# A change to a kernel

A Trainium2 kernel in raw Bass. Each change is traced through the code before it is run; then its result is given, and at the end why.

## The inputs

From the reference program:

~~~python
kernel_name = 'mk_early_fusion_d1_tok_img4096_r4_01d379'
~~~

The reference program's inputs, by name, type and shape:

~~~text
x: float32 [4, 128, 64, 2]
txt: float32 [4, 512, 1024]
L0_tok_log_dt: float32 [128]
L0_tok_B: float32 [128, 64, 2]
L0_tok_inv_A_real: float32 [128, 64]
L0_tok_A_imag: float32 [128, 64]
L0_attn_W_in: float32 [4096, 1024]
L0_attn_conv_w: float32 [2048, 4]
L0_attn_conv_b: float32 [2048]
L0_attn_Wx: float32 [96, 2048]
L0_attn_dt_ln_w: float32 [64]
L0_attn_b_ln_w: float32 [16]
L0_attn_c_ln_w: float32 [16]
L0_attn_Wdt: float32 [2048, 64]
L0_attn_dt_bias: float32 [2048]
L0_attn_A: float32 [2048, 16]
L0_attn_D_param: float32 [2048]
L0_attn_W_out: float32 [1024, 2048]
L0_ffn_A_w: float32 [512, 1024]
L0_ffn_B_w: float32 [1024, 512]
L0_ffn_Wq_w: float32 [16, 1024]
L0_ffn_keys: float32 [64, 16]
~~~

## The kernel

This version passes the check below. Parts that the changes do not touch are left out, as marked.

~~~python
import numpy as np
from contextlib import ExitStack
import concourse.bass as bass
from concourse import mybir
P = 128
F32 = mybir.dt.float32
F32R = mybir.dt.float32r
ALU = mybir.AluOpType
ACT = mybir.ActivationFunctionType
AX = mybir.AxisListType.X
B = 4
HS, NS = 128, 64
L = 1024
KC = L // P
TOK = 640
TT = TOK // P
HALF = TOK // 2
D = 2048
DC = D // P
N = 16
R = 64
RBC = R + 2 * N
TAPS = 4
E = 64
RANK = 8
RD = 16
BN = E * RANK
MC = BN // P
NA, NB1, NB2 = 16, 8, 8
NV = NA + NB1 + NB2
TWO_PI_HI = 6.28125
TWO_PI_MID = 0.0019350051879882812
TWO_PI_LO = 2 * np.pi - TWO_PI_HI - TWO_PI_MID
ROUND = 1.5 * 2.0 ** 23
PI_MAX = 3.1415925
LN_EPS = 1e-5
RMS_EPS = 1e-6
def tokens_part(nc, a, sem):
    with ExitStack() as ctx:
        sb = lambda name, shape: ctx.enter_context(nc.sbuf_tensor(name, shape, F32))
# ... lines 41 to 56 left out
        ps = [ctx.enter_context(nc.psum_tensor(f"t_ps{g}", [P, 8, 64], F32)) for g in range(8)]
        ld, dv, ac, mm, ev, st = (sem(f"t_{x}") for x in ("ld", "dv", "ac", "mm", "ev", "st"))
        marks = {}
        block = ctx.enter_context(nc.Block())
# ... lines 61 to 64 left out
        def over_v(x, n):
            return x.unsqueeze(2).broadcast_to([P, HS, n])
        @block.sync
        def _(sp):
            n = 0
            for half in range(2):
                rows = slice(64 * half, 64 * half + 64)
                for dst, src in ((aim, a["aimT"]), (iar, a["iarT"]), (br, a["brT"]), (bi, a["biT"])):
                    sp.dma_start(dst[rows, :], src).then_inc(ld, 16)
                sp.dma_start(cr[rows, :, :], a["crT"]).then_inc(ld, 16)
                sp.dma_start(ci[rows, :, :], a["ciT"]).then_inc(ld, 16)
                n += 6
            sp.dma_start(ldt[:, :], a["log_dt"].partition_broadcast(P)).then_inc(ld, 16)
            sp.dma_start(cst[:, :], a["cst"]).then_inc(ld, 16)
            assert n + 2 == 14
            sp.wait_ge(ev, 8)
            for hh in range(2):
                for c in range(B):
                    p0 = 64 * hh + NA * c
                    dst = a["h_all"][c, 64 * hh:64 * hh + 64, :].rearrange("h (a b) -> a h b", a=NA)
                    sp.dma_start(dst, kout[p0:p0 + NA, :, :]).then_inc(st, 16)
            for c in range(B):
                sp.dma_start(a["h_all"][c, P:TOK, :], a["txt"][c]).then_inc(st, 16)
            sp.wait_ge(st, 16 * 12)
        count = [0]
        marks_mag = 4
        marks_arg = (11, 18)
        @block.scalar
        def _(act):
            act.wait_ge(ld, 16 * 14)
            act.activation(small["dt"][:], ldt[:], ACT.Exp).then_inc(ac, 1)
            act.activation(small["are"][:], iar[:], ACT.Exp).then_inc(ac, 1)
            act.wait_ge(dv, marks_mag)
            act.activation(mag[:], mag[:], ACT.Exp).then_inc(ac, 1)
            for x, (t, m) in enumerate(((own, marks_arg[0]), (swp, marks_arg[1]))):
                act.wait_ge(dv, m)
                act.activation(t[:], t[:], ACT.Sin).then_inc(ac, 1)
        @block.vector
        def _(dve):
            def link(ins):
                count[0] += 1
                ins.then_inc(dv, 1)
                dve.wait_ge(dv, count[0])
# ... lines 108 to 187 left out
        def _(pe):
            pe.wait_ge(dv, marks["w"])
            for g in range(8):
                for x in range(8):
                    for hh in range(2):
                        h = 64 * hh + 8 * g + x
                        last = pe.matmul(ps[g][64 * hh:64 * hh + 64, x, :], w[:, h, :], e2[:, h, :],
                                         start=True, stop=True)
                last.then_inc(mm, 1)
CREDIT = 8
DMA = 16
RING_A, RING_U, RING_C = 4, 2, 3
SHARE = 4
def done(count):
    return count + CREDIT
def stored(count):
    return DMA * count + DMA
def over_chunks(eng, body):
    with eng.Fori(0, DC // 2 - 1) as c2:
        for place in range(2):
            body(2 * c2 + place, place, c2, False)
    for place in range(2):
        body(DC - 2 + place, place, DC // 2 - 1, place == 1)
def newton_step(dve, v, r, t, eps, counter, at):
    dve.scalar_tensor_tensor(out=t, in0=v, scalar=eps, in1=r, op0=ALU.add, op1=ALU.mult).then_inc(counter, 1)
    dve.wait_ge(counter, done(at + 1))
    dve.tensor_tensor(t, t, r, ALU.mult).then_inc(counter, 1)
    dve.wait_ge(counter, done(at + 2))
    dve.tensor_scalar(t, t, -0.5, 1.5, ALU.mult, ALU.add).then_inc(counter, 1)
    dve.wait_ge(counter, done(at + 3))
    dve.tensor_tensor(r, r, t, ALU.mult).then_inc(counter, 1)
    dve.wait_ge(counter, done(at + 4))
def row(t, i):
    return t[bass.ds(i, 1)].squeeze(0)
def mixer_part(nc, a, sem):
    with ExitStack() as ctx:
        sb = lambda name, shape: ctx.enter_context(nc.sbuf_tensor(name, shape, F32))
        pair = lambda name: [sem(f"{name}{x}") for x in range(2)]
        b_bc, c_bc = sb("b_bc", [P, N, TOK]), sb("c_bc", [P, N, TOK])
        xnT = sb("xnT", [P, 2, KC, TOK])
        decay = sb("decay", [P, RING_A, TOK])
        drive = sb("drive", [P, RING_U, TOK])
        prod = sb("prod", [P, RING_C, TOK])
        u_new = sb("u_new", [P, TOK])
        raw = sb("raw", [P, TAPS - 1 + TOK])
        u_y = sb("u_y", [P, 2, TOK])
        delta = sb("delta", [P, 2, TOK])
        du = sb("du", [P, 2, TOK])
# ... lines 236 to 241 left out
        w_x = sb("w_x_sb", [P, DC * RBC])
        a_par = sb("a_par", [P, DC * N])
        conv_w = sb("conv_w_sb", [P, DC * TAPS])
        vec = sb("vec", [P, 3 * DC])
        conv_b, dt_bias, d_par = (vec[:, DC * x:DC * x + DC] for x in range(3))
        ln_w = sb("ln_w", [P, RBC])
        ident = sb("ident_sb", [P, P])
        h_t = sb("h_t", [P, 2, L])
        stats = sb("stats", [P, 2, 2, 6])
        mv = sb("mv", [P, 4])
        carrier = sb("ln_carrier", [P, 1])
        ssm = sb("ssm", [P, TT, RBC])
        ssm_ms = sb("ssm_ms", [P, 3, TT])
        ssm_r = sb("ssm_r", [P, 3, TT])
# ... lines 256 to 259 left out
        bank_pair = lambda name: ctx.enter_context(nc.psum_tensor(name, [P, 2, 512], F32))
        y_ps, g0, state_ps = bank_pair("y_ps"), bank_pair("g0"), bank_pair("state_ps")
        STATES = 3
        states = state_ps[:].rearrange("p x t -> p (x t)")[:, 0:STATES * HALF].rearrange("p (s t) -> p s t", t=HALF)
        g1 = ctx.enter_context(nc.psum_tensor("g1", [P, 512], F32))
        ssm_ps = ctx.enter_context(nc.psum_tensor("ssm_ps", [P, 512], F32))
        h_first = b_bc[:].rearrange("p n t -> p (n t)")
        xn_out = decay[:].rearrange("p a t -> p (a t)")
        id_ld, cst_ld, ht_ld, bc_st = sem("id_ld"), sem("cst_ld"), pair("ht_ld"), sem("bc_st")
        h0_ld = [sem(f"h0_ld{t}") for t in range(TT)]
        xn_st, xn_ld = pair("xn_st"), sem("xn_ld")
        wu_ld, wg_ld, wdt_ld, uy_ld = pair("wu_ld"), pair("wg_ld"), pair("wdt_ld"), pair("uy_ld")
        bc_ld = [sem(f"bc_ld{g}") for g in range(4)]
        u_st, y_st = sem("u_st"), sem("y_st")
        names = ("setup ln_bn ln_stat ln_root ln_newton ln_xn ln_tr ln_cp u_mm u_raw u_tap u_conv u_sig u_act wx_mm "
                 "rms_dve rms_root ssm_tr ssm_cp dl_mm dl_act dl_add du_ok g_mm g_act g_sig "
                 "exp_ok drive_ok drive_own scan_ok prod_ok sum_ok y_half y_gate y_ok ln_carried").split()
        counters = [sem(n) for n in names]
        (setup, ln_bn, ln_stat, ln_root, ln_newton, ln_xn, ln_tr, ln_cp, u_mm, u_raw, u_tap, u_conv, u_sig, u_act, wx_mm,
         rms_dve, rms_root, ssm_tr, ssm_cp, dl_mm, dl_act, dl_add, du_ok, g_mm, g_act, g_sig,
         exp_ok, drive_ok, drive_own, scan_ok, prod_ok, sum_ok, y_half, y_gate, y_ok, ln_carried) = counters
        with nc.Block() as credits:
            @credits.gpsimd
            def _(pool):
                for s in counters:
                    pool.sem_inc(s, CREDIT)
                for s in (u_st, y_st, *xn_st):
                    pool.sem_inc(s, DMA)
        block = ctx.enter_context(nc.Block())
        v2 = lambda t: t.rearrange("p (x t) -> p x t", x=2)
        hv = lambda t: t[:, :, 0:HALF]
        half = lambda x: slice(HALF * x, HALF * x + HALF)
        RMS_STEPS = 14
        first_banks = (g0, y_ps)
        def h_at(k, place):
            return h_first[:, L * k:L * k + L] if place is None else h_t[:, place]
        def over_first(eng, body):
            with eng.Fori(0, DC // 2 - 2) as c2:
                for place in range(2):
                    body(2 * c2 + place, place, c2, True)
            for c in range(DC - 4, DC):
                body(c, c % 2, c // 2, c + TT < B * TT)
        def pool_drives(i, n):
            return (N - N // SHARE) * i + n + 1 - (n + 1) // SHARE
        def own_drives(i, n):
            return N // SHARE * i + (n + 1) // SHARE
        @block.sync
        def _(sp):
            sp.dma_start(ident[:], a["ident"]).then_inc(id_ld, DMA)
            for t in range(TT):
                sp.dma_start(h_at(t, None), row(a["h_rows"], t)).then_inc(h0_ld[t], DMA)
            def load_wu(c, place, j):
                sp.wait_ge(u_mm, done(j - 1))
                sp.dma_start(w_u[:, place], row(a["w_u"], c)).then_inc(wu_ld[place], DMA)
            def load_slot(c, place, i):
                sp.wait_ge(dl_mm, done(i - 1))
                sp.dma_start(w_dt[:, place], row(a["w_dt"], c)).then_inc(wdt_ld[place], DMA)
                sp.wait_ge(g_mm, done(2 * i - 2))
                sp.dma_start(w_g[:, place], row(a["w_g"], c)).then_inc(wg_ld[place], DMA)
                sp.wait_ge(y_st, stored(i - 1))
                sp.dma_start(u_y[:, place], row(a["u_scr"], i)).then_inc(uy_ld[place], DMA)
            def store_u(j):
                sp.wait_ge(u_act, done(j + 1))
                sp.dma_start(row(a["u_scr"], j), u_new[:]).then_inc(u_st, DMA)
            def store_y(b, c, place, i):
                sp.wait_ge(y_ok, done(i + 1))
                dst = a["y_scr"][TT * b:TT * b + TT, :, bass.ds(c, 1), :].squeeze(2).rearrange("t p k -> p t k")
                sp.dma_start(dst, u_y[:, place].rearrange("p (t k) -> p t k", t=TT)).then_inc(y_st, DMA)
            def broadcast_bc(b):
                sp.wait_ge(ssm_cp, done(2 * (b + 1)))
                sp.dma_start(a["bc_scr"][b], ssmT[R:RBC, :]).then_inc(bc_st, DMA)
                sp.wait_ge(bc_st, DMA * (b + 1))
                for g in range(4):
                    lo, hi = 4 * g, 4 * g + 4
                    k = N * (DC * b - 1) + hi
                    if b:
                        sp.wait_ge(drive_ok, done(pool_drives(DC * b - 1, hi - 1)))
                        sp.wait_ge(prod_ok, done(2 * k))
                    sp.dma_start(b_bc[:, lo:hi, :], a["bc_scr"][b, lo:hi, :].partition_broadcast(P)).then_inc(bc_ld[g], DMA)
                    sp.dma_start(c_bc[:, lo:hi, :],
                                 a["bc_scr"][b, N + lo:N + hi, :].partition_broadcast(P)).then_inc(bc_ld[g], DMA)
            def load_xn(b):
                for t in range(TT):
                    sp.dma_start(xnT[:, b % 2, :, P * t:P * t + P], a["xn_scr"][TT * b + t]).then_inc(xn_ld, DMA)
            load_wu(0, 0, 0)
            for dst, src in ((conv_w[:], a["conv_w"]), (conv_b, a["conv_b"]), (w_x[:], a["w_x"]), (a_par[:], a["A"]),
                             (dt_bias, a["dt_bias"]), (d_par, a["D"])):
                sp.dma_start(dst, src).then_inc(cst_ld, DMA)
            for x, name in enumerate(("dt_ln", "b_ln", "c_ln")):
                lo, hi = (0, R, R + N, RBC)[x:x + 2]
                sp.dma_start(ln_w[:, lo:hi], a[name].partition_broadcast(P)).then_inc(cst_ld, DMA)
            load_wu(1, 1, 1)
            with sp.Fori(0, DC // 2 - 1) as c2:
                for place in range(2):
                    c = 2 * c2 + place
                    load_wu(c + 2, place, c + 2)
                    store_u(c)
            for c in range(DC - 2, DC):
                store_u(c)
            sp.wait_ge(u_st, stored(DC))
            load_slot(0, 0, 0)
            load_wu(0, 0, DC)
            sp.wait_ge(xn_st[0], stored((B * TT - TT) // 2))
            sp.wait_ge(xn_st[1], stored((B * TT - TT + 1) // 2))
            load_xn(1)
            broadcast_bc(0)
            for b in range(B):
                ahead = b + 1 < B
                def slot(c, place, c2, last, b=b, ahead=ahead):
                    i = c + DC * b
                    if not last:
                        load_slot(c + 1, 1 - place, i + 1)
                        if ahead:
                            load_wu(c + 1, 1 - place, i + DC + 1)
                    if ahead:
                        store_u(i + DC)
                    if ahead and last:
                        sp.wait_ge(u_st, stored(DC * (b + 2)))
                        load_slot(0, 0, DC * (b + 1))
                        if b + 2 < B:
                            load_wu(0, 0, DC * (b + 2))
                            sp.wait_ge(g_mm, done(2 * DC * (b + 1)))
                            load_xn(b + 2)
                        broadcast_bc(b + 1)
                    store_y(b, c, place, i)
                over_chunks(sp, slot)
            sp.wait_ge(y_st, stored(DC * B))
        @block.scalar
        def _(act):
            def load_h(k, place):
                act.dma_start(h_t[:, place], row(a["h_rows"], k)).then_inc(ht_ld[place], DMA)
            def root(k):
                act.wait_ge(ln_stat, done(k + 1))
                act.activation(mv[:, 3:4], mv[:, 1:2], ACT.Ln, bias=consts[:, 0:1]).then_inc(ln_root, 1)
                act.wait_ge(ln_root, done(2 * k + 1))
                act.activation(mv[:, 2:3], mv[:, 3:4], ACT.Exp, scale=-0.5).then_inc(ln_root, 1)
            def norm_out(k, place, uses):
                act.wait_ge(ln_tr, done(k + 1))
                act.wait_ge(xn_st[place], stored(uses))
                act.copy(xn_out[:, L * place:L * place + L].rearrange("p (x k) -> p x k", x=2), state_ps[:]).then_inc(ln_cp, 1)
                act.wait_ge(ln_cp, done(k + 1))
                act.dma_start(row(a["xn_scr"], k), xn_out[:, L * place:L * place + L].rearrange("p (k t) -> p k t", t=P)
                              ).then_inc(xn_st[place], DMA)
            def u_out(c, j, bank):
                act.wait_ge(u_mm, done(j + 1))
                act.wait_ge(u_act, done(j))
                act.copy(v2(raw[:, TAPS - 1:]), hv(bank)).then_inc(u_raw, 1)
                act.wait_ge(wx_mm, done(j))
                act.wait_ge(u_st, stored(j))
                act.activation(v2(u_new[:]), hv(bank), ACT.Identity, bias=conv_b[:, bass.ds(c, 1)],
                               scale=conv_w[:, bass.ds(c * TAPS + TAPS - 1, 1)]).then_inc(u_tap, 1)
            def sigmoid(t, x, counter, at):
                act.activation(t, x, ACT.Exp, scale=-1.0).then_inc(counter, 1)
                act.wait_ge(counter, done(at + 1))
                act.activation(t, t, ACT.Ln, bias=consts[:, 2:3]).then_inc(counter, 1)
                act.wait_ge(counter, done(at + 2))
                act.activation(t, t, ACT.Exp, scale=-1.0).then_inc(counter, 1)
            def u_sigmoid(j):
                act.wait_ge(u_conv, done(3 * j + 3))
                sigmoid(raw[:, TAPS - 1:], u_new[:], u_sig, 3 * j)
            def softplus(step, c, place, i, y_used):
                bias = dt_bias[:, bass.ds(c, 1)]
                if step == 0:
                    act.wait_ge(dl_mm, done(i + 1))
                    act.wait_ge(du_ok, done(i - 1))
                    act.wait_ge(dl_add, done(i))
                    act.wait_ge(y_ok, done(y_used))
                    act.activation(v2(delta[:, place]), hv(g0), ACT.Relu, bias=bias).then_inc(dl_act, 1)
                    act.activation(v2(sp_tmp[:]), hv(g0), ACT.Abs, bias=bias).then_inc(dl_act, 1)
                elif step == 1:
                    act.wait_ge(dl_act, done(4 * i + 2))
                    act.activation(sp_tmp[:], sp_tmp[:], ACT.Exp, scale=-1.0).then_inc(dl_act, 1)
                else:
                    act.wait_ge(dl_act, done(4 * i + 3))
                    act.activation(sp_tmp[:], sp_tmp[:], ACT.Ln, bias=consts[:, 2:3]).then_inc(dl_act, 1)
            def gate(x, i):
                act.wait_ge(g_mm, done(2 * i + x + 1))
                act.wait_ge(y_ok, done(i))
                act.copy(s_gate[:, half(x)], g1[:, 0:HALF]).then_inc(g_act, 1)
            def gate_sigmoid(i, steps):
                act.wait_ge(g_act, done(2 * i + 2))
                act.wait_ge(dl_add, done(steps))
                sigmoid(sp_tmp[:], s_gate[:], g_sig, 3 * i)
            def ssm_root(b):
                act.wait_ge(rms_dve, done(RMS_STEPS * b + 6))
                act.activation(ssm_t[:], ssm_ms[:], ACT.Ln, bias=consts[:, 1:2]).then_inc(rms_root, 1)
                act.wait_ge(rms_root, done(2 * b + 1))
                act.activation(ssm_r[:], ssm_t[:], ACT.Exp, scale=-0.5).then_inc(rms_root, 1)
            def ssm_out(b):
                act.wait_ge(ssm_tr, done(b + 1))
                act.copy(ssmT[:, 0:4 * P], g0[0:RBC, 0, :]).then_inc(ssm_cp, 1)
                act.copy(ssmT[:, 4 * P:], g0[0:RBC, 1, 0:P]).then_inc(ssm_cp, 1)
            act.preload_act_table_set("natural_log_exp_and_others")
            act.wait_ge(setup, done(7))
# ... lines 454 to 456 left out
            for t in range(TT):
                if t + 1 < TT:
                    root(t + 1)
                act.wait_ge(ln_tr, done(t + 1))
                act.copy(xnT[:, 0, :, P * t:P * t + P],
                         first_banks[t % 2][:].rearrange("p x (k t) -> p (x k) t", t=P)).then_inc(ln_cp, 1)
            act.wait_ge(cst_ld, DMA * 9)
            def first(c, place, c2, norm):
                k = c + TT
                u_out(c, c, first_banks[place])
                if norm:
                    root(k)
                u_sigmoid(c)
                if norm:
                    norm_out(k, 1 - place, c2)
                    if not isinstance(c, int) or k + 2 < B * TT:
                        load_h(k + 2, 1 - place)
            over_first(act, first)
            for s in range(2):
                act.wait_ge(xn_st[s], stored((B * TT - TT + s) // 2))
            ssm_root(0)
            ssm_out(0)
            for b in range(B):
# ... lines 480 to 482 left out
                def slot(c, place, c2, last, b=b, ahead=ahead):
                    i = c + DC * b
                    finish = ahead and last
                    for n in range(N):
                        k = N * i + n
                        if n == 0:
                            act.wait_ge(dl_add, done(i + 1))
                        act.wait_ge(scan_ok, done(2 * (k - RING_A + 1)))
                        act.activation(decay[:, n % RING_A], delta[:, place], ACT.Exp,
                                       scale=a_par[:, bass.ds(c * N + n, 1)]).then_inc(exp_ok, 1)
                        if n == (6 if finish else 8) and ahead:
                            u_out(c, i + DC, g0)
                        if n == (9 if finish else 13):
                            gate(0, i)
                        if 12 <= n < 15 and not last:
                            softplus(n - 12, c + 1, 1 - place, i + 1, i)
                        if n == (11 if finish else 15) and ahead:
                            u_sigmoid(i + DC)
                        if n == 15 and finish:
                            ssm_root(b + 1)
                    gate(1, i)
                    gate_sigmoid(i, i + 1 if last else i + 2)
                    if finish:
                        ssm_out(b + 1)
                over_chunks(act, slot)
        @block.gpsimd
        def _(pool):
            def silu(j):
                pool.wait_ge(u_sig, done(3 * j + 3))
                pool.tensor_tensor(u_new[:], u_new[:], raw[:, TAPS - 1:], ALU.mult).then_inc(u_act, 1)
            with pool.Fori(0, DC) as c:
                silu(c)
            for b in range(B):
                ahead = b + 1 < B
                def slot(c, place, c2, last, b=b, ahead=ahead):
                    i = c + DC * b
                    finish = ahead and last
                    for n in range(N):
                        k = N * i + n
                        if n == 0:
                            pool.wait_ge(du_ok, done(i + 1))
                        if n % 4 == 0:
                            pool.wait_ge(bc_ld[n // 4], 2 * DMA * (b + 1))
                        if n == 12 and finish:
                            silu(i + DC)
                        if n % SHARE == SHARE - 1:
                            continue
                        pool.wait_ge(scan_ok, done(2 * (k - RING_U + 1)))
                        pool.tensor_tensor(drive[:, n % RING_U], du[:, place], b_bc[:, n], ALU.mult).then_inc(drive_ok, 1)
                    if ahead and not last:
                        silu(i + DC)
                over_chunks(pool, slot)
        @block.vector
        def _(dve):
            def moments(k, place):
                for x in range(2):
                    dve.bn_stats(stats[:, 0 if place is None else place, x],
                                 h_at(k, place)[:, 512 * x:512 * x + 512]).then_inc(ln_bn, 1)
                dve.wait_ge(ln_bn, done(2 * k + 2))
                dve.wait_ge(ln_xn, done(k))
                dve.tensor_copy(carrier[:], stats[:, 0, 0, 0:1]).then_inc(ln_carried, 1)
                dve.bn_aggr(mv[:, 0:2], stats[:, 0 if place is None else place].rearrange("p x s -> p (x s)")).then_inc(ln_stat, 1)
            def normalize(k, place):
                dve.wait_ge(ln_root, done(2 * k + 2))
                newton_step(dve, mv[:, 1:2], mv[:, 2:3], mv[:, 3:4], LN_EPS, ln_newton, 4 * k)
                dve.tensor_scalar(h_at(k, place), h_at(k, place), mv[:, 0:1], mv[:, 2:3],
                                  ALU.subtract, ALU.mult).then_inc(ln_xn, 1)
            def conv(s, c, j):
                if s == 0:
                    dve.wait_ge(u_raw, done(j + 1))
                    dve.wait_ge(u_tap, done(j + 1))
                else:
                    dve.wait_ge(u_conv, done(3 * j + s))
                lo = TAPS - 2 - s
                dve.scalar_tensor_tensor(out=u_new[:], in0=raw[:, lo:lo + TOK],
                                         scalar=conv_w[:, bass.ds(c * TAPS + TAPS - 2 - s, 1)], in1=u_new[:],
                                         op0=ALU.mult, op1=ALU.add).then_inc(u_conv, 1)
            def step_size(place, i, uses):
                dve.wait_ge(dl_act, done(4 * i + 4))
                dve.tensor_tensor(delta[:, place], delta[:, place], sp_tmp[:], ALU.add).then_inc(dl_add, 1)
                dve.wait_ge(dl_add, done(i + 1))
                dve.wait_ge(uy_ld[place], DMA * uses)
                dve.tensor_tensor(du[:, place], delta[:, place], u_y[:, place], ALU.mult).then_inc(du_ok, 1)
            parts = ((0, R), (R, R + N), (R + N, RBC))
            def ssm_squares(b):
                at = RMS_STEPS * b
                dve.wait_ge(wx_mm, done(DC * (b + 1)))
                dve.tensor_copy(ssm[:].rearrange("p t r -> p (t r)"), ssm_ps[:, 0:TT * RBC]).then_inc(rms_dve, 1)
                dve.wait_ge(rms_dve, done(at + 1))
                dve.wait_ge(ln_tr, done(TT * B))
                sq = h_t[:, 0, 0:TT * RBC].rearrange("p (t r) -> p t r", r=RBC)
                dve.tensor_tensor(sq, ssm[:], ssm[:], ALU.mult).then_inc(rms_dve, 1)
                dve.wait_ge(rms_dve, done(at + 2))
                for x, (lo, hi) in enumerate(parts):
                    dve.tensor_reduce(ssm_ms[:, x], sq[:, :, lo:hi], AX, ALU.add).then_inc(rms_dve, 1)
                dve.wait_ge(rms_dve, done(at + 5))
                dve.tensor_tensor(ssm_ms[:], ssm_ms[:], inv_count[:], ALU.mult).then_inc(rms_dve, 1)
            def ssm_scale(b):
                at = RMS_STEPS * b
                dve.wait_ge(rms_root, done(2 * b + 2))
                newton_step(dve, ssm_ms[:], ssm_r[:], ssm_t[:], RMS_EPS, rms_dve, at + 6)
                for x, (lo, hi) in enumerate(parts):
                    dve.tensor_tensor(ssm[:, :, lo:hi], ssm[:, :, lo:hi],
                                      ssm_r[:, x].unsqueeze(2).broadcast_to([P, TT, hi - lo]), ALU.mult).then_inc(rms_dve, 1)
                dve.wait_ge(rms_dve, done(at + 13))
                dve.tensor_tensor(ssm[:], ssm[:], ln_w[:].unsqueeze(1).broadcast_to([P, TT, RBC]), ALU.mult).then_inc(rms_dve, 1)
            dve.memset(consts[:, 0:1], LN_EPS).then_inc(setup, 1)
            dve.memset(consts[:, 1:2], RMS_EPS).then_inc(setup, 1)
# ... lines 591 to 593 left out
            dve.memset(zero[:], 0.0).then_inc(setup, 1)
            dve.memset(raw[:, 0:TAPS - 1], 0.0).then_inc(setup, 1)
            dve.wait_ge(setup, done(7))
            for t in range(TT):
# ... lines 598 to 601 left out
            def first(c, place, c2, norm):
                k = c + TT
                if norm:
                    dve.wait_ge(ht_ld[1 - place], DMA * (c2 + 1))
                    moments(k, 1 - place)
                for s in range(TAPS - 1):
                    conv(s, c, c)
                if norm:
                    normalize(k, 1 - place)
            over_first(dve, first)
            ssm_squares(0)
            ssm_scale(0)
            for b in range(B):
                ahead = b + 1 < B
                step_size(0, DC * b, DC // 2 * b + 1)
                def slot(c, place, c2, last, b=b, ahead=ahead):
                    i = c + DC * b
                    finish = ahead and last
                    def scan(h):
# ... lines 621 to 635 left out
                    for n in range(N):
                        k = N * i + n
                        s0 = n - (6 if finish else 9)
                        if 0 <= s0 < 3 and ahead:
                            conv(s0, c, i + DC)
                        if n == 13 and finish:
                            ssm_squares(b + 1)
# ... lines 643 to 656 left out
                        if m % SHARE == SHARE - 1:
                            dve.wait_ge(scan_ok, done(2 * (N * i + m - RING_U + 1)))
                            dve.tensor_tensor(drive[:, m % RING_U], du[:, place], b_bc[:, m], ALU.mult).then_inc(drive_own, 1)
                        product(2 * n)
                    product(2 * N - 1)
# ... lines 662 to 664 left out
                    dve.scalar_tensor_tensor(out=v2(u_y[:, place]), in0=v2(u_y[:, place]), scalar=d_par[:, bass.ds(c, 1)],
                                             in1=hv(y_ps), op0=ALU.mult, op1=ALU.add).then_inc(y_half, 1)
                    dve.wait_ge(g_sig, done(3 * i + 3))
                    dve.tensor_tensor(s_gate[:], s_gate[:], sp_tmp[:], ALU.mult).then_inc(y_gate, 1)
# ... lines 669 to 673 left out
        def _(pe):
            def norm_transpose(k, place, bank):
                pe.wait_ge(ln_xn, done(k + 1))
                for m in range(KC):
                    last = pe.transpose(bank[:, m // 4, P * (m % 4):P * (m % 4) + P], h_at(k, place)[:, P * m:P * m + P], ident[:])
                last.then_inc(ln_tr, 1)
            def u_step(m, place, bank, xn):
                for x in range(2):
                    last = pe.matmul(bank[:, x, 0:HALF], w_u[:, place, m, :], xnT[:, xn, m, half(x)],
                                     start=(m == 0), stop=(m == KC - 1))
                if m == KC - 1:
                    last.then_inc(u_mm, 1)
            def u_first(place, c, uses):
                pe.wait_ge(wu_ld[place], DMA * uses)
                pe.wait_ge(u_tap, done(c - 1))
                for m in range(KC):
                    u_step(m, place, first_banks[place], 0)
            def gate_step(s, place, xn):
                x = s // (KC // 2)
                for m in (2 * s % KC, 2 * s % KC + 1):
                    last = pe.matmul(g1[:, 0:HALF], w_g[:, place, m, :], xnT[:, xn, m, half(x)],
                                     start=(m == 0), stop=(m == KC - 1))
                if m == KC - 1:
                    last.then_inc(g_mm, 1)
            def clear_ssm():
                pe.matmul(ssm_ps[:, 0:TT * RBC], zero[:], w_x[0:1, 0:TT * RBC], start=True, stop=False, skip_group_check=True)
            def wx(c, j):
                pe.wait_ge(u_act, done(j + 1))
                for t in range(TT):
                    last = pe.matmul(ssm_ps[:, RBC * t:RBC * t + RBC], u_new[:, P * t:P * t + P], w_x[:, bass.ds(c * RBC, RBC)],
                                     start=False, stop=False, skip_group_check=True)
                last.then_inc(wx_mm, 1)
            def ssm_transpose(b):
                pe.wait_ge(rms_dve, done(RMS_STEPS * (b + 1)))
                pe.wait_ge(u_tap, done(DC * (b + 1)))
                for t in range(TT):
                    last = pe.transpose(g0[0:RBC, t // 4, P * (t % 4):P * (t % 4) + P], ssm[:, t, :], ident[:])
                last.then_inc(ssm_tr, 1)
            def step_product(place, i, uses):
                pe.wait_ge(wdt_ld[place], DMA * uses)
                for x in range(2):
                    last = pe.matmul(g0[:, x, 0:HALF], w_dt[:, place, :], ssmT[0:R, half(x)], start=True, stop=True)
                last.then_inc(dl_mm, 1)
            pe.wait_ge(id_ld, DMA)
            pe.wait_ge(setup, done(7))
            for t in range(TT):
                pe.wait_ge(ln_cp, done(t - 1))
                norm_transpose(t, None, first_banks[t % 2])
            pe.wait_ge(cst_ld, DMA * 9)
            clear_ssm()
            pe.wait_ge(ln_cp, done(TT))
            u_first(0, 0, 1)
            def first(c, place, c2, norm):
                if not isinstance(c, int) or c + 1 < DC:
                    u_first(1 - place, c + 1, c2 + 1 + place)
                wx(c, c)
                if norm:
                    pe.wait_ge(ln_cp, done(c + TT))
                    norm_transpose(c + TT, 1 - place, state_ps)
            over_first(pe, first)
            ssm_transpose(0)
            for b in range(B):
# ... lines 736 to 738 left out
                if ahead:
                    pe.wait_ge(rms_dve, done(RMS_STEPS * b + 1))
                    clear_ssm()
                    pe.wait_ge(xn_ld, TT * DMA * (b + 1))
                def slot(c, place, c2, last, b=b, ahead=ahead):
                    i = c + DC * b
                    j = i + DC
                    finish = ahead and last
                    for n in range(N):
                        k = N * i + n
                        if n == 0 and ahead:
                            pe.wait_ge(wu_ld[place], DMA * (c2 + (DC // 2 * (b + 1) + 1)))
                            pe.wait_ge(dl_act, done(4 * i + 4))
                        if ahead:
                            for m in ((2 * n, 2 * n + 1) if finish else range(3) if n == 0 else (n + 2,)):
                                if m < KC:
                                    u_step(m, place, g0, (b + 1) % 2)
                        g = n - (4 if finish else 6)
                        if g == 0:
                            pe.wait_ge(wg_ld[place], DMA * (c2 + (DC // 2 * b + 1)))
                            pe.wait_ge(g_act, done(2 * i))
                        if g == KC // 2:
                            pe.wait_ge(g_act, done(2 * i + 1))
                        if 0 <= g < KC:
                            gate_step(g, place, b % 2)
                        if n == 8 and not last:
                            if ahead:
                                pe.wait_ge(u_tap, done(j + 1))
                            else:
                                pe.wait_ge(dl_act, done(4 * i + 4))
                            step_product(1 - place, i + 1, c2 + (DC // 2 * b + 1 + place))
                        if n == 12 and finish:
                            wx(c, j)
                        if n == 0:
                            pe.wait_ge(y_half, done(i))
                        for x in range(2):
                            pe.wait_ge(prod_ok, done(2 * k + x + 1))
                            mm = pe.matmul(y_ps[:, x, 0:HALF], ident[:], prod[:, n % RING_C, half(x)],
                                           start=(n == 0), stop=(n == N - 1))
                        mm.then_inc(sum_ok, 1)
                    if ahead and not last:
                        wx(c, j)
                    if finish:
                        ssm_transpose(b + 1)
                over_chunks(pe, slot)
def output_part(nc, a, sem):
    TILES = B * TT
    with ExitStack() as ctx:
        sb = lambda name, shape: ctx.enter_context(nc.sbuf_tensor(name, shape, F32))
        pair = lambda name: [sem(f"{name}{x}") for x in range(2)]
        split = lambda name, shape: [ctx.enter_context(nc.sbuf_tensor(f"{name}_{x}", shape, F32R)) for x in ("hi", "lo")]
# ... lines 790 to 806 left out
        psum = lambda name, shape: ctx.enter_context(nc.psum_tensor(name, shape, F32))
# ... lines 808 to 816 left out
        with nc.Block() as credits:
            @credits.gpsimd
            def _(pool):
                for s in counters:
                    pool.sem_inc(s, CREDIT)
                for s in out_st:
                    pool.sem_inc(s, DMA)
        block = ctx.enter_context(nc.Block())
        SEL = 9
        def over_tiles(eng, body):
            with eng.Fori(0, TILES // 2 - 1) as q2:
                for place in range(2):
                    body(2 * q2 + place, place, q2, False)
            for place in range(2):
                body(TILES - 2 + place, place, TILES // 2 - 1, place == 1)
        @block.sync
        def _(sp):
            def load(q):
                sp.wait_ge(y_lo_ok, done(q))
                sp.dma_start(y_raw[:], row(a["y_scr"], q)).then_inc(y_ld, DMA)
            def load_h(q, place, uses):
                sp.wait_ge(out_st[place], stored(uses))
                sp.dma_start(h[:, place], row(a["h_rows"], q)).then_inc(h_ld[place], DMA)
            load(0)
            sp.dma_start(ident[:], a["ident"]).then_inc(ld, DMA)
            for c in range(DC):
                sp.wait_ge(w_lo_ok, done(c - len(stage) + 1))
                sp.dma_start(stage[c % len(stage)], a["w_out"][:, c, :]).then_inc(stage_ld[c % len(stage)], DMA)
            sp.wait_ge(w_lo_ok, done(DC - len(stage) + 1))
            load_h(0, 0, 0)
            for dst, src in ((w_q[:], a["w_q"]), (w_a[:], a["w_a"]), (keys[:], a["keysT"]), (w_b[:], a["w_b"])):
                sp.dma_start(dst, src).then_inc(ld, DMA)
            load(1)
            sp.wait_ge(w_lo_ok, done(DC))
            def tile(q, place, q2, last):
                if not last:
                    if not isinstance(q, int):
                        load(q + 2)
                    load_h(q + 1, 1 - place, q2 if place == 0 else q2 + 1)
                sp.wait_ge(out_ok, done(q + 1))
                sp.dma_start(row(a["out"], q), h[:, place]).then_inc(out_st[place], DMA)
            over_tiles(sp, tile)
            for s in out_st:
                sp.wait_ge(s, stored(TILES // 2))
        @block.tensor
        def _(pe):
            def project(q, weights, middle):
                pe.wait_ge(y_lo_ok, done(q + 1))
                pe.wait_ge(h2_ok, done(q))
                for c in range(DC):
                    weights(c)
                    if c == DC // 2:
                        middle()
                    for y, w in ((y_hi, w_hi), (y_hi, w_lo), (y_lo, w_hi)):
                        for x in range(2):
                            last = pe.matmul(o_ps[:, 512 * x:512 * x + 512], y[:, c, :], w[:, c, 512 * x:512 * x + 512],
                                             start=(c == 0 and w is w_hi and y is y_hi), stop=(c == DC - 1 and y is y_lo))
                last.then_inc(o_mm, 1)
            def gated_transposes(q):
                pe.wait_ge(zg_ok, done(q + 1))
                for m in range(MC):
                    mm = pe.transpose(t_ps[:, P * m:P * m + P], zg[:, P * m:P * m + P], ident[:])
                mm.then_inc(zt_mm, 1)
            project(0, lambda c: pe.wait_ge(w_lo_ok, done(c + 1)), lambda: None)
            pe.wait_ge(ld, DMA * 5)
            def tile(q, place, q2, last):
                pe.wait_ge(xn_ok, done(q + 1))
                pe.wait_ge(zt_cp, done(q))
                for m in range(KC):
                    mm = pe.transpose(t_ps[:, P * m:P * m + P], xn[:, P * m:P * m + P], ident[:])
                mm.then_inc(xt_mm, 1)
                pe.wait_ge(xt_cp, done(q + 1))
                for m in range(KC):
                    mm = pe.matmul(s_ps[0:RD, 0:P], w_q[:, m, :], xnT[:, m, :], start=(m == 0), stop=(m == KC - 1))
                mm.then_inc(q_mm, 1)
                pe.wait_ge(zg_ok, done(q))
                for m in range(KC):
                    mm = pe.matmul(z_ps[:], xnT[:, m, :], w_a[:, m, :], start=(m == 0), stop=(m == KC - 1))
                mm.then_inc(z_mm, 1)
                pe.wait_ge(q_cp, done(q + 1))
                pe.matmul(s_ps[:, P:P + E], qT[:], keys[:], start=True, stop=True).then_inc(s_mm, 1)
                if last:
                    gated_transposes(q)
                else:
                    project(q + 1, lambda c: None, lambda: gated_transposes(q))
                pe.wait_ge(zt_cp, done(q + 1))
                pe.wait_ge(out_ok, done(q))
                for m in range(MC):
                    for x in range(2):
                        mm = pe.matmul(f_ps[:, 512 * x:512 * x + 512], zgT[:, m, :], w_b[:, m, 512 * x:512 * x + 512],
                                       start=(m == 0), stop=(m == MC - 1))
                mm.then_inc(f_mm, 1)
            over_tiles(pe, tile)
        @block.scalar
        def _(act):
            def root(q):
                act.wait_ge(o_stat, done(q + 1))
                act.activation(mv[:, 2:3], mv[:, 1:2], ACT.Ln, bias=eps[:]).then_inc(o_root, 1)
                act.wait_ge(o_root, done(2 * q + 1))
                act.activation(mv[:, 3:4], mv[:, 2:3], ACT.Exp, scale=-0.5).then_inc(o_root, 1)
            act.preload_act_table_set("natural_log_exp_and_others")
            act.wait_ge(o_setup, done(1))
            def split_y(q):
                act.wait_ge(y_ld, DMA * (q + 1))
                act.wait_ge(o_mm, done(q))
                act.copy(y_hi[:], y_raw[:]).then_inc(y_hi_ok, 1)
            split_y(0)
            for c in range(DC):
                act.wait_ge(stage_ld[c % len(stage)], DMA * (c // len(stage) + 1))
                act.copy(w_hi[:, c], stage[c % len(stage)]).then_inc(w_hi_ok, 1)
            root(0)
            def tile(q, place, q2, last):
                if not last:
                    split_y(q + 1)
                act.wait_ge(xt_mm, done(q + 1))
                act.wait_ge(z_mm, done(q))
                act.copy(xnT[:].rearrange("p k t -> p (k t)"), t_ps[:]).then_inc(xt_cp, 1)
                act.wait_ge(q_mm, done(q + 1))
                act.copy(qT[:], s_ps[0:RD, 0:P]).then_inc(q_cp, 1)
                act.wait_ge(sel, done(SEL * q + 3))
                act.activation(ex[:], score[:], ACT.Exp, bias=scal[:, 0:1]).then_inc(sel_exp, 1)
                act.wait_ge(zt_mm, done(q + 1))
                act.wait_ge(f_mm, done(q))
                act.copy(zgT[:].rearrange("p m t -> p (m t)"), t_ps[:, 0:BN]).then_inc(zt_cp, 1)
                if not last:
                    root(q + 1)
            over_tiles(act, tile)
# ... lines 944 to 960 left out
            def split_y(q):
                dve.wait_ge(y_hi_ok, done(q + 1))
                dve.wait_ge(o_mm, done(q))
                dve.tensor_tensor(y_lo[:], y_raw[:], y_hi[:].bitcast(F32), ALU.subtract).then_inc(y_lo_ok, 1)
# ... lines 965 to 973 left out
                def link(step, ins):
                    ins.then_inc(sel, 1)
                    dve.wait_ge(sel, done(at + step))
# ... lines 977 to 1005 left out
def build(nc, a):
    with ExitStack() as ctx:
        sem = lambda name: ctx.enter_context(nc.semaphore(name))
        tokens_part(nc, a, sem)
        mixer_part(nc, a, sem)
        output_part(nc, a, sem)
# ... lines 1012 to 1046 left out
def kernel(**inputs):
# ... lines 1048 to 1051 left out
    a = {k: nc.dram_tensor(f"in_{k}", v.shape, F32, kind="ExternalInput").ap() for k, v in arrays.items()}
    for name, shape in (("h_all", [B, TOK, L]), ("u_scr", [B * DC, P, TOK]), ("y_scr", [B * TT, P, DC, P]),
                        ("bc_scr", [B, 2 * N, TOK]), ("xn_scr", [B * TT, P, KC, P])):
        a[name] = nc.dram_tensor(name, shape, F32, kind="Internal").ap()
    out = nc.dram_tensor("out", [B, TOK, L], F32, kind="ExternalOutput").ap()
# ... lines 1057 to 1062 left out
~~~

## The check

Each version is built for the chip and then run in the instruction-level simulator with its race detector on. The run must end, and the outputs must be finite and agree with the reference within bounds. A version can fail by a data race, a semaphore race, a deadlock, NaN or inf, wrong values, a read of memory that it has not written, or a refusal by the build. The simulator fills memory that was never written with NaN and refuses most reads of bytes that still belong to an earlier tile.

## Change 1, to the kernel above

~~~diff
--- before.py
+++ after.py
@@ -77,14 +77,14 @@
             sp.dma_start(ldt[:, :], a["log_dt"].partition_broadcast(P)).then_inc(ld, 16)
             sp.dma_start(cst[:, :], a["cst"]).then_inc(ld, 16)
             assert n + 2 == 14
+            for c in range(B):
+                sp.dma_start(a["h_all"][c, P:TOK, :], a["txt"][c]).then_inc(st, 16)
             sp.wait_ge(ev, 8)
             for hh in range(2):
                 for c in range(B):
                     p0 = 64 * hh + NA * c
                     dst = a["h_all"][c, 64 * hh:64 * hh + 64, :].rearrange("h (a b) -> a h b", a=NA)
                     sp.dma_start(dst, kout[p0:p0 + NA, :, :]).then_inc(st, 16)
-            for c in range(B):
-                sp.dma_start(a["h_all"][c, P:TOK, :], a["txt"][c]).then_inc(st, 16)
             sp.wait_ge(st, 16 * 12)
         count = [0]
         marks_mag = 4
@@ -197,7 +197,7 @@
 CREDIT = 8
 DMA = 16
 RING_A, RING_U, RING_C = 4, 2, 3
-SHARE = 4
+SHARE = 8
 def done(count):
     return count + CREDIT
 def stored(count):
@@ -293,6 +293,7 @@
         first_banks = (g0, y_ps)
         def h_at(k, place):
             return h_first[:, L * k:L * k + L] if place is None else h_t[:, place]
+        u_first_tiles = (u_new[:], du[:, 0])
         def over_first(eng, body):
             with eng.Fori(0, DC // 2 - 2) as c2:
                 for place in range(2):
@@ -318,9 +319,9 @@
                 sp.dma_start(w_g[:, place], row(a["w_g"], c)).then_inc(wg_ld[place], DMA)
                 sp.wait_ge(y_st, stored(i - 1))
                 sp.dma_start(u_y[:, place], row(a["u_scr"], i)).then_inc(uy_ld[place], DMA)
-            def store_u(j):
+            def store_u(j, u=u_new[:]):
                 sp.wait_ge(u_act, done(j + 1))
-                sp.dma_start(row(a["u_scr"], j), u_new[:]).then_inc(u_st, DMA)
+                sp.dma_start(row(a["u_scr"], j), u).then_inc(u_st, DMA)
             def store_y(b, c, place, i):
                 sp.wait_ge(y_ok, done(i + 1))
                 dst = a["y_scr"][TT * b:TT * b + TT, :, bass.ds(c, 1), :].squeeze(2).rearrange("t p k -> p t k")
@@ -353,9 +354,9 @@
                 for place in range(2):
                     c = 2 * c2 + place
                     load_wu(c + 2, place, c + 2)
-                    store_u(c)
+                    store_u(c, u_first_tiles[place])
             for c in range(DC - 2, DC):
-                store_u(c)
+                store_u(c, u_first_tiles[c % 2])
             sp.wait_ge(u_st, stored(DC))
             load_slot(0, 0, 0)
             load_wu(0, 0, DC)
@@ -400,13 +401,13 @@
                 act.wait_ge(ln_cp, done(k + 1))
                 act.dma_start(row(a["xn_scr"], k), xn_out[:, L * place:L * place + L].rearrange("p (k t) -> p k t", t=P)
                               ).then_inc(xn_st[place], DMA)
-            def u_out(c, j, bank):
+            def u_out(c, j, bank, u, used):
                 act.wait_ge(u_mm, done(j + 1))
                 act.wait_ge(u_act, done(j))
                 act.copy(v2(raw[:, TAPS - 1:]), hv(bank)).then_inc(u_raw, 1)
-                act.wait_ge(wx_mm, done(j))
-                act.wait_ge(u_st, stored(j))
-                act.activation(v2(u_new[:]), hv(bank), ACT.Identity, bias=conv_b[:, bass.ds(c, 1)],
+                act.wait_ge(wx_mm, done(used))
+                act.wait_ge(u_st, stored(used))
+                act.activation(v2(u), hv(bank), ACT.Identity, bias=conv_b[:, bass.ds(c, 1)],
                                scale=conv_w[:, bass.ds(c * TAPS + TAPS - 1, 1)]).then_inc(u_tap, 1)
             def sigmoid(t, x, counter, at):
                 act.activation(t, x, ACT.Exp, scale=-1.0).then_inc(counter, 1)
@@ -414,9 +415,9 @@
                 act.activation(t, t, ACT.Ln, bias=consts[:, 2:3]).then_inc(counter, 1)
                 act.wait_ge(counter, done(at + 2))
                 act.activation(t, t, ACT.Exp, scale=-1.0).then_inc(counter, 1)
-            def u_sigmoid(j):
+            def u_sigmoid(j, u):
                 act.wait_ge(u_conv, done(3 * j + 3))
-                sigmoid(raw[:, TAPS - 1:], u_new[:], u_sig, 3 * j)
+                sigmoid(raw[:, TAPS - 1:], u, u_sig, 3 * j)
             def softplus(step, c, place, i, y_used):
                 bias = dt_bias[:, bass.ds(c, 1)]
                 if step == 0:
@@ -463,10 +464,10 @@
             act.wait_ge(cst_ld, DMA * 9)
             def first(c, place, c2, norm):
                 k = c + TT
-                u_out(c, c, first_banks[place])
+                u_out(c, c, first_banks[place], u_first_tiles[place], c - 1)
                 if norm:
                     root(k)
-                u_sigmoid(c)
+                u_sigmoid(c, u_first_tiles[place])
                 if norm:
                     norm_out(k, 1 - place, c2)
                     if not isinstance(c, int) or k + 2 < B * TT:
@@ -491,13 +492,13 @@
                         act.activation(decay[:, n % RING_A], delta[:, place], ACT.Exp,
                                        scale=a_par[:, bass.ds(c * N + n, 1)]).then_inc(exp_ok, 1)
                         if n == (6 if finish else 8) and ahead:
-                            u_out(c, i + DC, g0)
+                            u_out(c, i + DC, g0, u_new[:], i + DC)
                         if n == (9 if finish else 13):
                             gate(0, i)
                         if 12 <= n < 15 and not last:
                             softplus(n - 12, c + 1, 1 - place, i + 1, i)
                         if n == (11 if finish else 15) and ahead:
-                            u_sigmoid(i + DC)
+                            u_sigmoid(i + DC, u_new[:])
                         if n == 15 and finish:
                             ssm_root(b + 1)
                     gate(1, i)
@@ -507,11 +508,12 @@
                 over_chunks(act, slot)
         @block.gpsimd
         def _(pool):
-            def silu(j):
+            def silu(j, u=u_new[:]):
                 pool.wait_ge(u_sig, done(3 * j + 3))
-                pool.tensor_tensor(u_new[:], u_new[:], raw[:, TAPS - 1:], ALU.mult).then_inc(u_act, 1)
-            with pool.Fori(0, DC) as c:
-                silu(c)
+                pool.tensor_tensor(u, u, raw[:, TAPS - 1:], ALU.mult).then_inc(u_act, 1)
+            with pool.Fori(0, DC // 2) as c2:
+                for place in range(2):
+                    silu(2 * c2 + place, u_first_tiles[place])
             for b in range(B):
                 ahead = b + 1 < B
                 def slot(c, place, c2, last, b=b, ahead=ahead):
@@ -547,15 +549,15 @@
                 newton_step(dve, mv[:, 1:2], mv[:, 2:3], mv[:, 3:4], LN_EPS, ln_newton, 4 * k)
                 dve.tensor_scalar(h_at(k, place), h_at(k, place), mv[:, 0:1], mv[:, 2:3],
                                   ALU.subtract, ALU.mult).then_inc(ln_xn, 1)
-            def conv(s, c, j):
+            def conv(s, c, j, u=u_new[:]):
                 if s == 0:
                     dve.wait_ge(u_raw, done(j + 1))
                     dve.wait_ge(u_tap, done(j + 1))
                 else:
                     dve.wait_ge(u_conv, done(3 * j + s))
                 lo = TAPS - 2 - s
-                dve.scalar_tensor_tensor(out=u_new[:], in0=raw[:, lo:lo + TOK],
-                                         scalar=conv_w[:, bass.ds(c * TAPS + TAPS - 2 - s, 1)], in1=u_new[:],
+                dve.scalar_tensor_tensor(out=u, in0=raw[:, lo:lo + TOK],
+                                         scalar=conv_w[:, bass.ds(c * TAPS + TAPS - 2 - s, 1)], in1=u,
                                          op0=ALU.mult, op1=ALU.add).then_inc(u_conv, 1)
             def step_size(place, i, uses):
                 dve.wait_ge(dl_act, done(4 * i + 4))
@@ -605,12 +607,13 @@
                     dve.wait_ge(ht_ld[1 - place], DMA * (c2 + 1))
                     moments(k, 1 - place)
                 for s in range(TAPS - 1):
-                    conv(s, c, c)
+                    conv(s, c, c, u_first_tiles[place])
                 if norm:
                     normalize(k, 1 - place)
             over_first(dve, first)
             ssm_squares(0)
             ssm_scale(0)
+            dve.wait_ge(u_st, stored(DC))
             for b in range(B):
                 ahead = b + 1 < B
                 step_size(0, DC * b, DC // 2 * b + 1)
@@ -697,10 +700,10 @@
                     last.then_inc(g_mm, 1)
             def clear_ssm():
                 pe.matmul(ssm_ps[:, 0:TT * RBC], zero[:], w_x[0:1, 0:TT * RBC], start=True, stop=False, skip_group_check=True)
-            def wx(c, j):
+            def wx(c, j, u=u_new):
                 pe.wait_ge(u_act, done(j + 1))
                 for t in range(TT):
-                    last = pe.matmul(ssm_ps[:, RBC * t:RBC * t + RBC], u_new[:, P * t:P * t + P], w_x[:, bass.ds(c * RBC, RBC)],
+                    last = pe.matmul(ssm_ps[:, RBC * t:RBC * t + RBC], u[:, P * t:P * t + P], w_x[:, bass.ds(c * RBC, RBC)],
                                      start=False, stop=False, skip_group_check=True)
                 last.then_inc(wx_mm, 1)
             def ssm_transpose(b):
@@ -726,7 +729,7 @@
             def first(c, place, c2, norm):
                 if not isinstance(c, int) or c + 1 < DC:
                     u_first(1 - place, c + 1, c2 + 1 + place)
-                wx(c, c)
+                wx(c, c, u_first_tiles[place])
                 if norm:
                     pe.wait_ge(ln_cp, done(c + TT))
                     norm_transpose(c + TT, 1 - place, state_ps)
~~~

### Trace

**Step 1. The hunks.**
- tokens sync: four `txt` stores into `h_all[c, P:TOK]` move ahead of `wait_ge(ev, 8)`; semaphore `st`.
- `SHARE` 4 to 8: split of the `drive` products between gpsimd and vector, counters `drive_ok`, `drive_own`.
- `u_first_tiles = (u_new[:], du[:, 0])`.
- `store_u`, `silu`, `conv`, `wx`, `u_sigmoid` take a tile; in the first phase it alternates with `place`.
- `u_out` takes `u, used`: `wx_mm` and `u_st` waits use `c - 1` in the first phase and `i + DC` later.
- The gpsimd loop is unrolled by two, `DC // 2` trips.
- vector gains `dve.wait_ge(u_st, stored(DC))` before the batch loop.

**Step 2. The `txt` stores.** Does any wait depend on their place? `st` is waited on only at `16 * 12`, and 8 + 4 DMAs make 12. Rows P..TOK are disjoint from rows 0..127 written from `kout`. The source is an input. The total wait needs every increment, so it stays sound.

**Step 3. `SHARE = 8`, gpsimd.** The skip is at n = 7 and 15, leaving 14 drives a slot. `pool_drives(i, n)` gives 14i + n + 1 - (n+1)//8: n = 3 gives 14i+4, n = 7 gives 14i+7, n = 15 gives 14i+14. `own_drives` gives 2i, 2i+1 from n = 7, 2i+2 at n = 15. Both agree with the issued counts.

**Step 4. Ring and broadcast under the new share.** At n = 8, gpsimd writes slot 0 after `scan_ok` done(2*(k-1)), so both halves of scans through n = 6, slot 0's last reader, are over. Vector at m = 7 writes slot 1 after scans through 5. `broadcast_bc` waits for `pool_drives(DC*b-1, hi-1)` and products through hi-1; the vector-made drive 7 feeds scan 7 and then product 7. The scan's own waits are partly left out; the helper formulas adapt to the constant.

**Step 5. Shapes and engines of `du[:, 0]`.** It is [P, 640] fp32 in SBUF. `v2(u)` splits it 2 by 320 as it does `delta[:, place]`. `wx` slices `u[:, P*t:P*t+P]`, valid on the tensor and on the view. Activation, vector, gpsimd, matmul and DMA may all read it. `u_out` writes it with an Identity activation before `conv` adds to it, behind `u_tap` done(j+1). No unwritten bytes are read.

**Step 6. Handover of `du[:, 0]` to `step_size`.** c = 15 uses it last. The last readers are `wx(15)` and store 15. `ssm_squares(0)` waits `wx_mm` done(16); the added wait asks `u_st` 272, which is the credit 16 plus 16 full stores. Store 16 needs `u_act` done(17), hence vector's later `conv`, so it cannot contribute. This handover closes.

**Step 7. `raw`, `wx_mm` and banks.** `raw` is single: `u_out(c)` still waits `u_act` done(c), so silu c-1 has read it. `wx_mm` done(c-1) means `wx` 0..c-2 finished, which includes the last reader of this tile, and the tensor queue completes matmuls in order. `u_first(c)` waits `u_tap` done(c-1), freeing the bank used at c-2. The gpsimd loop runs 8 trips of two, j = 0..15. All agree.

**Step 8. The `u_st` wait in the first phase.** The lines are `act.wait_ge(u_st, stored(used))` with used = c - 1, and `sp.dma_start(row(a["u_scr"], j), u).then_inc(u_st, DMA)`. Values:
- c = 0: stored(-1) = 0, passes.
- c = 1: stored(0) = 16, the credit.
- c = 2: stored(1) = 32, meant as store 0 landed.
- c = 7: stored(6) = 112, meant as stores 0..5 landed.
- c = 15: stored(14) = 240, stores 0..13.

Can a later store's increments arrive before the wait passes?

**Step 9. Following c = 2.** `u_out(2)` first waits `u_act` done(2), meaning silu 1 is complete. That is exactly what `store_u(1)` waits for, so sync may have issued store 1 already. What would hold store 1 until store 0 has landed? Sync does `load_wu(3, ...)`, waiting `u_mm` done(2), then `store_u(1)`, waiting `u_act` done(2); neither involves `u_st`. The scalar path to silu 1 went through `u_out(1)`, whose `u_st` wait was 16, already met by the credit. So stores 0 and 1 can both be in flight on one semaphore, and 32 may be reached by a mixture of their increments.

**Step 10. Does queue order rescue it?** Both stores issue from sync. The Trainium skill's DMA page, "Why a DMA increments its semaphore by 16", says that engines finish independently and that with two DMAs in flight on one semaphore a wait for the earlier count can pass through the later one's increments. It asks for one semaphore per in-flight slot. Its section on two DMAs through the same engine also gives the queue no completion order across engines. Nothing closes the suspicion.

**Step 11. Consequence and other trips.** At c = 7 stores 5 and 6 may be out together while the wait is for 112; at c = 15 stores 13 and 14. Once passed, the activation overwrites the tile that the older store may still read: at c = 2 `u_new` against store 0. The old `stored(j)` had exactly j issued stores and store j impossible before tap j, so its wait was a total. The new one is a partial count. The double-buffered streams `wu_ld`, `ht_ld`, `xn_st` carry a semaphore per place; `u_st` remains single.

**Step 12. Deadlock and later batches.** The new waits are weaker or lie behind stores sync issues without vector's batch work, so no cycle appears. In the batches used = i + DC equals all stores issued so far, a total again.

**Step 13. Forecast.** The share change, moved stores and handover hold on the printed lines. The fault is the `u_st` wait from c = 2 on, which increments of two unordered stores can meet. The overwritten tile is a data race that follows from it, but the ambiguous wait comes first, so a semaphore race is the expected report.

Verdict before the run: it fails with a semaphore race (chance of passing: 8 in 100).

### Result

The version failed with a semaphore race.

~~~text
SemaphoreRace: Activation (I-15903) waits for semaphore $131 u_st >= 32, which can be met by SP (I-480) (incremented it to 32) and also by SP (I-498) (incremented it to 48): on hardware the wait may pass after either.
~~~

## Trying a fix

Steps 8 to 11 found this fault. The wait for `u_st >= 32` on Activation is `stored(1)` at c = 2, meant for store 0; the two SP increments, to 32 and to 48, are stores 0 and 1 in flight together. A repair has to give each tile's stores their own semaphore.

~~~diff
--- before.py
+++ after.py
@@ -271,5 +271,5 @@
         wu_ld, wg_ld, wdt_ld, uy_ld = pair("wu_ld"), pair("wg_ld"), pair("wdt_ld"), pair("uy_ld")
         bc_ld = [sem(f"bc_ld{g}") for g in range(4)]
-        u_st, y_st = sem("u_st"), sem("y_st")
+        u_st, u1_st, y_st = sem("u_st"), sem("u1_st"), sem("y_st")
         names = ("setup ln_bn ln_stat ln_root ln_newton ln_xn ln_tr ln_cp u_mm u_raw u_tap u_conv u_sig u_act wx_mm "
                  "rms_dve rms_root ssm_tr ssm_cp dl_mm dl_act dl_add du_ok g_mm g_act g_sig "
@@ -284,5 +284,5 @@
                 for s in counters:
                     pool.sem_inc(s, CREDIT)
-                for s in (u_st, y_st, *xn_st):
+                for s in (u_st, u1_st, y_st, *xn_st):
                     pool.sem_inc(s, DMA)
         block = ctx.enter_context(nc.Block())
@@ -295,4 +295,5 @@
             return h_first[:, L * k:L * k + L] if place is None else h_t[:, place]
         u_first_tiles = (u_new[:], du[:, 0])
+        u_first_st = (u_st, u1_st)
         def over_first(eng, body):
             with eng.Fori(0, DC // 2 - 2) as c2:
@@ -320,7 +321,7 @@
                 sp.wait_ge(y_st, stored(i - 1))
                 sp.dma_start(u_y[:, place], row(a["u_scr"], i)).then_inc(uy_ld[place], DMA)
-            def store_u(j, u=u_new[:]):
+            def store_u(j, u=u_new[:], st=u_st):
                 sp.wait_ge(u_act, done(j + 1))
-                sp.dma_start(row(a["u_scr"], j), u).then_inc(u_st, DMA)
+                sp.dma_start(row(a["u_scr"], j), u).then_inc(st, DMA)
             def store_y(b, c, place, i):
                 sp.wait_ge(y_ok, done(i + 1))
@@ -355,8 +356,9 @@
                     c = 2 * c2 + place
                     load_wu(c + 2, place, c + 2)
-                    store_u(c, u_first_tiles[place])
+                    store_u(c, u_first_tiles[place], u_first_st[place])
             for c in range(DC - 2, DC):
-                store_u(c, u_first_tiles[c % 2])
-            sp.wait_ge(u_st, stored(DC))
+                store_u(c, u_first_tiles[c % 2], u_first_st[c % 2])
+            for s in u_first_st:
+                sp.wait_ge(s, stored(DC // 2))
             load_slot(0, 0, 0)
             load_wu(0, 0, DC)
@@ -376,5 +378,5 @@
                         store_u(i + DC)
                     if ahead and last:
-                        sp.wait_ge(u_st, stored(DC * (b + 2)))
+                        sp.wait_ge(u_st, stored(DC * (b + 2) - DC // 2))
                         load_slot(0, 0, DC * (b + 1))
                         if b + 2 < B:
@@ -402,10 +404,10 @@
                 act.dma_start(row(a["xn_scr"], k), xn_out[:, L * place:L * place + L].rearrange("p (k t) -> p k t", t=P)
                               ).then_inc(xn_st[place], DMA)
-            def u_out(c, j, bank, u, used):
+            def u_out(c, j, bank, u, used, st, uses):
                 act.wait_ge(u_mm, done(j + 1))
                 act.wait_ge(u_act, done(j))
                 act.copy(v2(raw[:, TAPS - 1:]), hv(bank)).then_inc(u_raw, 1)
                 act.wait_ge(wx_mm, done(used))
-                act.wait_ge(u_st, stored(used))
+                act.wait_ge(st, stored(uses))
                 act.activation(v2(u), hv(bank), ACT.Identity, bias=conv_b[:, bass.ds(c, 1)],
                                scale=conv_w[:, bass.ds(c * TAPS + TAPS - 1, 1)]).then_inc(u_tap, 1)
@@ -465,5 +467,5 @@
             def first(c, place, c2, norm):
                 k = c + TT
-                u_out(c, c, first_banks[place], u_first_tiles[place], c - 1)
+                u_out(c, c, first_banks[place], u_first_tiles[place], c - 1, u_first_st[place], c2)
                 if norm:
                     root(k)
@@ -493,5 +495,5 @@
                                        scale=a_par[:, bass.ds(c * N + n, 1)]).then_inc(exp_ok, 1)
                         if n == (6 if finish else 8) and ahead:
-                            u_out(c, i + DC, g0, u_new[:], i + DC)
+                            u_out(c, i + DC, g0, u_new[:], i + DC, u_st, i + DC // 2)
                         if n == (9 if finish else 13):
                             gate(0, i)
@@ -614,5 +616,5 @@
             ssm_squares(0)
             ssm_scale(0)
-            dve.wait_ge(u_st, stored(DC))
+            dve.wait_ge(u1_st, stored(DC // 2))
             for b in range(B):
                 ahead = b + 1 < B
~~~

Before tap c, exactly c2 stores have been issued on its tile's semaphore, and store c needs that tap, so `stored(c2)` is a total. After the first phase `u_st` holds 8 stores; batch waits therefore drop by `DC // 2`, and vector's handover needs only `u1_st`. The new risks are a miscounted total, one more semaphore and its credit, and a likely absent use of `u_st` in left-out lines. A second fault hidden behind this one is possible but less likely than a pass. Chance of passing: 88 in 100.

The patched version passed the check.

The pass confirms that one semaphore per tile, with its waits recounted, removes the race; the patched version was not run on a chip. A semaphore per tile is not the only possible repair, as the try has it: issuing each store only after the one before it has landed would also make the count safe, but would give up the overlap of the two stores. The patch cures the fault: both tiles, the early `txt` stores and `SHARE = 8` stay, and no overlap of the change is given up. That no left-out line uses `u_st` was a guess, marked as likely. The share change and the moved stores passed only together with the rest.

## Why change 1 failed

The deciding rule comes from the Trainium skill's DMA page: with two DMAs in flight on one semaphore, a wait for the earlier one's count can pass through the later one's increments. Before the change, `stored(j)` asked for every store issued so far, and store j could not exist before tap j. A chip would be exposed as well: mixed engine completions could let the activation overwrite `u_new` while store 0 reads it (not run).

The trace in hindsight. The forecast was right. Steps 8 to 10 decided it, and they hold. Recounted, the later figures also stand: 112 at c = 7, 240 at c = 15, 272 for the vector wait.

Step 13's overwritten tile follows from the same wait, and the patched version does not have it. Its pass supports steps 2 and 3, on the moved stores and the share, within the simulator only. For step 6 it is weaker support, since the vector wait was rewritten there to `u1_st` at `stored(DC // 2)`, which is 144. Step 4 rested partly on scan code left out.

To carry over. When a single tile fed to DMA stores becomes two alternating tiles and the wait is relaxed by one store, check whether the next store is ordered after that wait, or after the completion of the stores that the wait counts. If it is ordered after neither, the shared completion semaphore no longer identifies the older store.
